# A change to a kernel

A Trainium2 kernel in Tile. Each change is traced through the code before it is run; then its result is given, and at the end why.

## The inputs

From the reference program:

~~~python
kernel_name = 'mk_gnn_ffn_d1_gnn_r8_6b59af'
~~~

The reference program's inputs, by name, type and shape:

~~~text
x: float32 [1250, 512]
src: int32 [20000]
dst: int32 [20000]
L0_gnn_Wq: float32 [512, 2048]
L0_gnn_bq: float32 [2048]
L0_gnn_Wk: float32 [512, 2048]
L0_gnn_bk: float32 [2048]
L0_gnn_Wv: float32 [512, 2048]
L0_gnn_bv: float32 [2048]
L0_gnn_Wskip: float32 [512, 2048]
L0_gnn_bskip: float32 [2048]
L0_gnn_Wlin: float32 [2048, 512]
L0_gnn_blin: float32 [512]
L0_gnn_gamma: float32 [512]
L0_gnn_beta: float32 [512]
L0_ffn_and_w1: float32 [160, 160]
L0_ffn_and_b1: float32 [160]
L0_ffn_and_w2: float32 [160, 160]
L0_ffn_and_b2: float32 [160]
L0_ffn_or_w1: float32 [160, 160]
L0_ffn_or_b1: float32 [160]
L0_ffn_or_w2: float32 [160, 160]
L0_ffn_or_b2: float32 [160]
L0_ffn_xor_w1: float32 [160, 160]
L0_ffn_xor_b1: float32 [160]
L0_ffn_xor_w2: float32 [160, 160]
L0_ffn_xor_b2: float32 [160]
~~~

## The kernel

This version passes the check below. Parts that the changes do not touch are left out, as marked.

~~~python
from contextlib import ExitStack
import concourse.bass as bass
import concourse.tile as tile
from concourse import mybir
from concourse._compat import with_exitstack
F = mybir.dt.float32
R = mybir.dt.float32r
H = mybir.dt.float16
B = mybir.dt.bfloat16
I = mybir.dt.int32
AF = mybir.ActivationFunctionType
OP = mybir.AluOpType
AX = mybir.AxisListType
N, D, NH, HC, E = 1250, 512, 4, 2048, 20000
KC = D // 128
TN = 125
NT = N // TN
GD = 8
EW = 128
NB = E // EW
NC, CN, CG = 4, 313, 44
NG = NC * CG
NQ = NG // 4
NS = NG * GD
NU = NS // 128
PAIRS = [(0,)] + [(t, t + 1) for t in range(1, NU, 2)]
EPS = 1e-5
BIG = 1e30
ROUND = float(1.5 * 2 ** 23)
def rows(ap, offset, pattern):
    return bass.AP(tensor=ap.tensor, offset=ap.offset + offset, ap=pattern)
@with_exitstack
def graph_ffn(ctx, tc, x, src, dst, WqT, WkT, WvT, WskT, Wlin, bias4, blin,
# ... lines 34 to 36 left out
    const = ctx.enter_context(tc.tile_pool(name="const", bufs=1))
    dram = ctx.enter_context(tc.tile_pool(name="dram", bufs=1, space=bass.MemoryType.DRAM))
    PS = bass.MemoryType.PSUM
    def copy_act(o, i, **k):
        act.activation(o, i, AF.Identity, **k)
    def mm3(o, lh, ll, rh, rl, first, last):
        pe.matmul(o, lh, rh, start=first, stop=False)
        pe.matmul(o, lh, rl, start=False, stop=False)
        pe.matmul(o, ll, rh, start=False, stop=last)
    table = dram.tile([N, 2 * D], H, name="table")
    dstp = dram.tile([NB + 2, EW], I, name="dstp")
    srcp = dram.tile([NB + 2, EW], I, name="srcp")
    pd = dram.tile([10, 128], F, name="pd")
    bnd = dram.tile([2, 256], F, name="bnd")
    reld = dram.tile([2, 128, EW], H, name="reld")
    psp = ctx.enter_context(ExitStack())
    ps = psp.enter_context(tc.tile_pool(name="ps", bufs=1, space=PS))
    m16 = ctx.enter_context(tc.tile_pool(name="m16", bufs=1, side="right"))
    mhi = m16.tile([128, KC, NH + 1, D], H, name="mhi")
    mlo = m16.tile([128, KC, NH + 1, D], H, name="mlo")
    warm = mlo[:, 0, 0, :]
    dve.memset(warm, 0.0)
    pw = ps.tile([128, D], F, name="b6")
    for k in range(8):
        pe.matmul(pw, warm[:, :128], warm, start=True, stop=True)
    idxT = const.tile([128, 256], I, name="idxT")
    jp = idxT[:, :128]
    pool.iota(jp, pattern=[[1, 128]], base=0, channel_multiplier=-1)
    identf = const.tile([128, 128], F, name="identf")
    dve.tensor_scalar(identf, jp, 0.0, None, op0=OP.is_equal)
    identh = const.tile([128, 128], H, name="identh")
    dve.tensor_scalar(identh, jp, 0.0, None, op0=OP.is_equal)
    pid = const.tile([128, 1], I, name="pid")
    pool.iota(pid, pattern=[[1, 1]], base=0, channel_multiplier=1)
    t8 = const.tile([128, 2], I, name="t8")
    dve.tensor_scalar(t8[:, 0:1], pid, 2, 7, op0=OP.logical_shift_right, op1=OP.bitwise_and)
    dve.tensor_scalar(t8[:, 1:2], pid, 3, None, op0=OP.bitwise_and)
    drow = const.tile([128, 1], F, name="drow")
    dve.tensor_copy(drow, t8[:, 0:1])
    hcol = const.tile([128, 1], F, name="hcol")
    dve.tensor_copy(hcol, t8[:, 1:2])
    h4 = const.tile([128, NH], F, name="h4")
    pool.iota(h4, pattern=[[1, NH]], base=0, channel_multiplier=0, allow_small_or_imprecise_dtypes=True)
    hmask = const.tile([128, NH], F, name="hmask")
    dve.tensor_scalar(hmask, h4, hcol, None, op0=OP.is_equal)
    s32 = const.tile([128, 4], I, name="s32")
    dve.tensor_scalar(s32[:, 0:1], pid, 31, None, op0=OP.bitwise_and)
    dve.tensor_scalar(s32[:, 1:2], pid, 5, None, op0=OP.logical_shift_right)
    s32f = const.tile([128, 2], F, name="s32f")
    dve.tensor_copy(s32f, s32[:, :2])
    selq = const.tile([128, 128], F, name="selq")
    pool.iota(selq, pattern=[[1, 32], [0, NH]], base=0, channel_multiplier=0, allow_small_or_imprecise_dtypes=True)
    dve.tensor_scalar(selq, selq, s32f[:, 0:1], None, op0=OP.is_equal)
    blk = const.tile([128, 4], F, name="blk")
    dve.tensor_scalar(blk, h4, s32f[:, 1:2], None, op0=OP.is_equal)
    zer = const.tile([128, 16], F, name="zer")
    dve.memset(zer, 0.0)
    g8 = const.tile([128, 2], F, name="g8")
    pool.iota(g8, pattern=[[128 * GD, 2]], base=0, channel_multiplier=GD, allow_small_or_imprecise_dtypes=True)
    d8 = const.tile([128, GD], F, name="d8")
    pool.iota(d8, pattern=[[1, GD]], base=0, channel_multiplier=0, allow_small_or_imprecise_dtypes=True)
    nthr = const.tile([128, 10], F, name="nthr")
    pool.iota(nthr, pattern=[[128, 10]], base=0, channel_multiplier=1, allow_small_or_imprecise_dtypes=True)
    w16 = const.tile([128, 4, 16], F, name="w16")
    pool.iota(w16, pattern=[[0, 4], [1, 16]], base=-16, channel_multiplier=0, allow_small_or_imprecise_dtypes=True)
    i16 = const.tile([128, 16], F, name="i16")
    pool.iota(i16, pattern=[[1, 16]], base=0, channel_multiplier=0, allow_small_or_imprecise_dtypes=True)
    gam = const.tile([128, D], F, name="gam")
    bet = const.tile([128, D], F, name="bet")
    w2b = const.tile([128, 480], F, name="w2b")
    b2b = const.tile([128, 2, 3], F, name="b2b")
    w18 = const.tile([18, 480], R, name="w18")
    bvW = const.tile([128, D], F, name="bvW")
    c0b = const.tile([128, D], F, name="c0b")
    slot = const.tile([128, 3, 16], F, name="slot")
    sloti = const.tile([128, 2, 16], I, name="sloti")
    seen = const.tile([1, 1], I, name="seen")
    sbT = const.tile([128, 4, NU], F, name="sbT")
    nrm = const.tile([128, NH, 2, 3], F, name="nrm")
    nrv = const.tile([128, 3, NH, 2], F, name="nrv")
    scA = const.tile([128, 2, NH], F, name="scA")
    scM = const.tile([128, 2, NH + 1], F, name="scM")
    scB = const.tile([128, 4, NH], F, name="scB")
    scR = const.tile([128, 3], F, name="scR")
    scO = const.tile([128, 2], F, name="scO")
    scZ = const.tile([128, NH], F, name="scZ")
    ubs = const.tile([128, KC, NH], F, name="ubs")
    bqk = const.tile([128, NH], F, name="bqk")
    XN = {c: const.tile([128, 2 * KC, 256], H, name=f"xn{c}") for c in range(2)}
    XV = {}
    a16p = ctx.enter_context(ExitStack())
    a16 = a16p.enter_context(tc.tile_pool(name="a16", bufs=1, side="right"))
    ahi = a16.tile([128, KC, NH, D], H, name="ahi")
    alo = a16.tile([128, KC, NH, D], H, name="alo")
    wb16 = a16.tile([128, KC, 2, NH], H, name="wb16")
    stg = ctx.enter_context(ExitStack())
    st = stg.enter_context(tc.tile_pool(name="st", bufs=4, side="left"))
    s1p = stg.enter_context(ExitStack())
    s1 = s1p.enter_context(tc.tile_pool(name="s1", bufs=1, side="left"))
    ones = st.tile([128, 128], F, name="ones", bufs=1)
    dve.memset(ones, 1.0)
    def bank(k, shape, dt=F):
        return ps.tile(shape, dt, name=f"b{k}" if k < 7 else "misc")
    squares = []
    nraw = [0]
    def raw_tile():
        nraw[0] += 1
        k = nraw[0] % 5
        if k < 2:
            return XN[k].bitcast(F).rearrange("p a (b c) -> p (a b) c", c=128).rearrange("p (t k) c -> p t (k c)", t=2)
        return st.tile([128, 2, D], F, name="raw", bufs=3)
    def load_pair(w, r0, side, sq, bias=(), diag=None):
        raw = raw_tile()
# ... lines 150 to 154 left out
        hi = st.tile([128, 2, D], R, name=side + "hi")
        lo = st.tile([128, 2, D], R, name=side + "lo")
# ... lines 157 to 162 left out
    def square():
        while squares:
            raw, sq = squares.pop(0)
            jk = st.tile([128, 2 * D], B, name="jk", bufs=1)
            act.activation(jk, raw.rearrange("p t d -> p (t d)"), AF.Square, accum_out=sq)
    bqs = st.tile([128, NH, KC, 16], R, name="bqs", bufs=1)
    bks = st.tile([128, NH, KC, 16], R, name="bks", bufs=1)
    blr = st.tile([1, D], F, name="blr", bufs=1)
    pool.dma_start(blr, blin)
    brow = s1.tile([64, 128], F, name="pk")
    pool.dma_start(brow, bias4)
    last = s1.tile([1, NB], I, name="last")
    pool.dma_start(last, rows(dst, EW - 1, [[E, 1], [EW, NB]]))
    NPAD = (NB + 2) * EW - E
    pool.dma_start(dstp.rearrange("(o a) b -> o (a b)", o=1)[:, :E], dst.rearrange("(o a) -> o a", o=1))
    pool.dma_start(srcp.rearrange("(o a) b -> o (a b)", o=1)[:, :E], src.rearrange("(o a) -> o a", o=1))
    padi = s1.tile([1, 2, 2 * EW], I, name="cur")
    pool.memset(padi[:, 0], 2000)
    pool.memset(padi[:, 1], 0)
    for k, e in enumerate((dstp, srcp)):
        pool.dma_start(e.rearrange("(o a) b -> o (a b)", o=1)[:, E:], padi[:, k, :NPAD])
    pcol = bank(7, [128, 64])
    pe.transpose(pcol, brow, identf[:64, :64])
    colf = s1.tile([128, 4, NH, KC], F, name="colf")
    dve.tensor_copy(colf.rearrange("p a b c -> p (a b c)"), pcol)
    zb = s1.tile([128, NH * KC * 16], F, name="oth")
# ... lines 189 to 195 left out
    def bias_sum(acc, raw, v, h, c):
        for t in range(2):
            b = colf[:, v, h, c + t:c + t + 1]
            if h == c == t == 0:
                dve.tensor_scalar(acc, raw[:, t], b, None, op0=OP.mult)
            else:
                dve.scalar_tensor_tensor(acc, raw[:, t], b, acc, op0=OP.mult, op1=OP.add)
    bsq = s1.tile([128, 3, NH, KC], F, name="bsq")
# ... lines 204 to 208 left out
    bqc = s1.tile([128, NH], F, name="bqc")
    dve.tensor_reduce(bqc, bsq[:, 2], axis=AX.X, op=OP.add)
    def bound(dst, k, a, b):
        t = s1.tile([128, 4], F, name="bnd", bufs=2)
        ti = t.bitcast(I)
        dve.tensor_mul(t[:, 0:1], a, b)
        dve.tensor_scalar(t[:, 0:1], t[:, 0:1], 1e-30, 1e30, op0=OP.max, op1=OP.min)
        dve.tensor_scalar(ti[:, 1:2], ti[:, 0:1], 23, None, op0=OP.logical_shift_right)
        dve.tensor_scalar(ti[:, 1:2], ti[:, 1:2], 129.0, None, op0=OP.add)
        di = dst.bitcast(I)
        dve.tensor_scalar(di[:, 1, k:k + 1], ti[:, 1:2], 1, 23, op0=OP.logical_shift_right,
                          op1=OP.logical_shift_left)
        dve.tensor_scalar(di[:, 0, k:k + 1], di[:, 1, k:k + 1], -1.0, float((254 + 15) << 23), op0=OP.mult,
                          op1=OP.add)
    def sums(src_, n, k=7):
        p = bank(k, [128, n])
        pe.matmul(p, ones, src_, start=True, stop=True)
        return p
    def newton(v, y, a):
        dve.tensor_scalar(y.bitcast(I), v.bitcast(I), -0.5, float(0x5F3759DF), op0=OP.mult, op1=OP.add)
        c = 1.0
        for _ in range(3):
            if v.shape[-1] == 1:
                dve.scalar_tensor_tensor(a, y, v, y, op0=OP.mult, op1=OP.mult)
            else:
                dve.tensor_mul(a, y, y)
                dve.tensor_mul(a, a, v)
            dve.scalar_tensor_tensor(y, a, 3.0 * c * c, y, op0=OP.subtract, op1=OP.mult)
            c *= -2.0 * c * c
        return 1.0 / c
    def norm_in():
        XS = {}
        def load(b):
            if b < NT // 2:
                XS[b] = s1.tile([TN, 2, D], F, name="xs", bufs=2)
                pool.dma_start(XS[b], x[2 * b * TN:2 * (b + 1) * TN, :].rearrange("(t p) d -> p t d", p=TN))
# ... lines 245 to 247 left out
        for b in range(NT // 2):
            mv = s1.tile([TN, 2, 2], F, name="mv", bufs=2)
            nr = s1.tile([TN, 3, 2], F, name="nr", bufs=2)
            xs = XS.pop(b)
            for k in range(2):
                bs = s1.tile([TN, 6], F, name="bs", bufs=2)
# ... lines 254 to 261 left out
            pk = s1.tile([TN, 2, 2, D], H, name="pk")
# ... lines 263 to 269 left out
    def plan():
        g16 = s1.tile([128, 128], F, name="g16")
        pool.iota(g16, pattern=[[1, 16], [0, GD]], base=0, channel_multiplier=0, allow_small_or_imprecise_dtypes=True)
        gq = s1.tile([128, 3], I, name="gq")
# ... lines 274 to 276 left out
        gf = s1.tile([128, 3], F, name="gf")
        dve.tensor_copy(gf, gq)
        dve.tensor_scalar(g16, g16, gf[:, 0:1], None, op0=OP.is_equal)
        gm = s1.tile([128, 8], F, name="gm")
        dve.tensor_scalar(gm, d8, gf[:, 1:2], None, op0=OP.is_equal)
        ck = s1.tile([NC * GD, 8], F, name="ck")
        cki = s1.tile([NC * GD, 2], I, name="cki")
# ... lines 284 to 290 left out
        cn = s1.tile([NC, 1], F, name="cn")
        dve.tensor_scalar(cn, pid[:NC, :], float(CN), None, op0=OP.mult)
        dm = s1.tile([128, GD], F, name="dm")
        dve.tensor_scalar(dm, d8, gf[:, 2:3], None, op0=OP.is_equal)
        lastf = s1.tile([1, NB], F, name="junk")
        dve.tensor_copy(lastf, last)
        pb = bank(6, [128, NB])
        pe.matmul(pb, ones[:1, :], lastf, start=True, stop=True)
        lb = s1.tile([128, NB], H, name="lb")
        copy_act(lb, pb)
        junk = s1.tile([128, NB], F, name="junk")
        yield
        def count(o, e, thr):
            w = e.shape[-1]
            dve.scalar_tensor_tensor(junk[:, :w], e, thr, one_w[:, :w], op0=OP.is_lt, op1=OP.mult, accum_out=o)
        one_w = s1.tile([128, NB], B, name="one_w")
        dve.memset(one_w, 1.0)
        pc = s1.tile([128, 2, 10], F, name="pc")
# ... lines 309 to 312 left out
        pi = s1.tile([128, 10], I, name="pi")
        dve.tensor_copy(pi, pc[:, 0])
        pw = s1.tile([128, 10, EW], I, name="wi")
# ... lines 316 to 327 left out
        pn = s1.tile([NC * GD, 5, w], F, name="wi")
# ... lines 329 to 336 left out
        dve.scalar_tensor_tensor(pn[:, 4, :], pn[:, 1, :], float(EW), pn[:, 0, :], op0=OP.subtract, op1=OP.is_le)
        pt = bank(6, [NC, w])
        pe.matmul(pt, ck[:, 4:8], pn[:, 4, :], start=True, stop=True)
        dve.tensor_add(nx, pt, io)
# ... lines 341 to 343 left out
        cu = s1.tile([NC, CG + 1], F, name="cu")
# ... lines 345 to 351 left out
        bn = s1.tile([NC, 2, CG], F, name="bn")
# ... lines 353 to 356 left out
        bc = s1.tile([128, 2, 2], F, name="bc")
# ... lines 358 to 360 left out
        bi = s1.tile([128, 2], I, name="bi")
        dve.tensor_copy(bi, bc[:, 0, :])
        wp = s1.tile([128, 2], F, name="wp")
# ... lines 364 to 368 left out
        ci = s1.tile([128, 2], I, name="ci")
        dve.tensor_copy(ci, wp)
        wi = s1.tile([128, 2, 2, EW], I, name="wi")
# ... lines 372 to 377 left out
        rel = s1.tile([128, 2, EW], H, name="rel")
# ... lines 379 to 381 left out
        ge = s1.tile([128, 2, EW], H, name="ge")
        dve.tensor_scalar(ge, rel, 0.0, None, op0=OP.is_ge)
        cs = s1.tile([128, 2], F, name="cs")
# ... lines 385 to 388 left out
        fl = s1.tile([128, 1], F, name="fl")
# ... lines 390 to 397 left out
        v8 = s1.tile([128, GD], F, name="v8", bufs=2)
        sl = s1.tile([128, 2, 2, GD], F, name="sl")
# ... lines 400 to 407 left out
        def to_slots(v, n, k0):
            mv = s1.tile([128, 2, n, 8, GD], F, name=f"mv{n}")
            for g in range(2):
                dve.tensor_tensor(mv[:, g], v[:, g, :, None, :].to_broadcast([128, n, 8, GD]),
                                  gm[:, None, :, None].to_broadcast([128, n, 8, GD]), op=OP.mult)
            p = bank(6, [128, 2, n, 8, GD])
            for g in range(2):
                pe.matmul(p[:, g].rearrange("p k t d -> p (k t d)"), g16, mv[:, g].rearrange("p k t d -> p (k t d)"),
                          start=True, stop=True)
            for g in range(2):
                dve.tensor_tensor(mv[:, g], p[:, g], dm[:, None, None, :].to_broadcast([128, n, 8, GD]), op=OP.mult)
                dve.tensor_reduce(slot[:, k0:k0 + n, 8 * g:8 * g + 8], mv[:, g], axis=AX.X, op=OP.add)
# ... lines 420 to 422 left out
        srch = s1.tile([128, 2, EW], H, name="srch")
        copy_act(srch, wi[:, :, 1, :])
        pt = bank(6, [128, 2, 128], H)
        for g in range(2):
            pe.transpose(pt[:, g, :], srch[:, g, :], identh)
        copy_act(idxT, pt.rearrange("p a b -> p (a b)"))
        yield
        ct = s1.tile([128, 2, 1, GD], F, name="ct")
# ... lines 431 to 438 left out
    def ffn_weights():
        w1r = s1.tile([18, 480], F, name="pk")
        for k in range(3):
            pool.dma_start(w1r[6 * k:6 * k + 6, :], w1e)
        pool.dma_start(gam, rows(gamma, 0, [[0, 128], [1, D]]))
        pool.dma_start(bet, rows(beta, 0, [[0, 128], [1, D]]))
        pool.dma_start(w2b, rows(w2c, 0, [[0, 128], [1, 480]]))
        for r in range(2):
            pool.dma_start(b2b[:, r, :], rows(b2c, 0, [[0, 128], [1, 3]]))
        yield
        yield
        yield
        yield
        hi = s1.tile([18, 480], R, name="xs", bufs=2)
        dve.tensor_copy(hi, w1r)
        lo = s1.tile([18, 480], F, name="xs", bufs=2)
        dve.tensor_sub(lo, w1r, hi.bitcast(F))
        pm = s1.tile([18, 3], F, name="pm")
        dve.tensor_copy(pm[:, 0:1], pid[:18, :])
        dve.tensor_scalar(pm[:, 1:2], pm[:, 0:1], 5.5, None, op0=OP.is_gt)
        dve.tensor_scalar(pm[:, 2:3], pm[:, 0:1], 11.5, None, op0=OP.is_lt)
        dve.tensor_mul(pm[:, 0:1], pm[:, 1:2], pm[:, 2:3])
        dve.tensor_scalar(pm[:, 1:2], pm[:, 0:1], -1.0, 1.0, op0=OP.mult, op1=OP.add)
        hm = w1r
        dve.tensor_scalar(hm, hi.bitcast(F), pm[:, 1:2], None, op0=OP.mult)
        dve.scalar_tensor_tensor(w18, lo, pm[:, 0:1], hm, op0=OP.mult, op1=OP.add)
        yield
    def scales_a(pub):
        rw = st.tile([16, D], F, name="raw", bufs=3)
        copy_act(rw, pub)
        pt = bank(7, [128, KC, 16])
        for i in range(KC):
            pe.transpose(pt[:, i, :], rw[:, i * 128:(i + 1) * 128], identf[:16, :16])
        b = s1.tile([128, 2, KC, NH], F, name="bcol")
        for k in range(2):
            dve.tensor_reduce(b[:, k], pt[:, :, 8 * k:8 * k + 8].rearrange("p i (h l) -> p i h l", l=2), axis=AX.X, op=OP.add)
        for k, c in enumerate((2.0 ** -5, 2.0 ** -3, 8.0)):
            dve.tensor_scalar(scB[:, k], scA[:, 0], c, None, op0=OP.mult)
        dve.tensor_scalar(scB[:, 3], scA[:, 1], 2.0 ** -18 / float(D) ** 0.5, None, op0=OP.mult)
        def each(k):
            return scB[:, None, k].to_broadcast([128, KC, NH])
        dve.tensor_mul(ubs, b[:, 0], each(0))
        dve.tensor_mul(b[:, 1], b[:, 1], each(1))
        dve.tensor_copy(wb16[:, :, 0, :], b[:, 1])
        dve.tensor_sub(wb16[:, :, 1, :], b[:, 1], wb16[:, :, 0, :])
        t = s1.tile([128, NH], F, name="hm")
        dve.tensor_mul(t, scB[:, 3], hmask)
        dve.tensor_reduce(scR[:, 0:1], t, axis=AX.X, op=OP.add)
        dve.tensor_scalar(scR[:, 1:2], scR[:, 0:1], -1.0, None, op0=OP.mult)
        pq = sums(bqc, NH)
        dve.tensor_mul(bqk, pq, scB[:, 2])
    def chain(*gs):
        for g in gs:
            yield from g
    plan_work = chain(plan())
    norm_work = chain(norm_in(), ffn_weights())
    def advance(g, n=1):
        for _ in range(n):
            next(g, None)
    def evac(hi, lo, p, s):
        copy_act(hi, p, scale=s)
        dve.scalar_tensor_tensor(lo, p, s, hi, op0=OP.mult, op1=OP.subtract)
    LP, MV, MW, MS = {}, {}, {}, {}
    def load_a(u):
        h, c2 = divmod(u, 2)
        r0 = h * D + c2 * 256
        LP[u] = (load_pair(WqT, r0, "L", nrm[:, h, 0, c2:c2 + 1]), load_pair(WkT, r0, "R", nrm[:, h, 1, c2:c2 + 1]))
    def load_first():
        raw = [raw_tile() for _ in range(2)]
        pr = [[st.tile([128, 2, D], R, name=side + k) for k in ("hi", "lo")] for side in "LR"]
        for t in range(2):
            for r, (hi, lo), w in zip(raw, pr, (WqT, WkT)):
                sp.dma_start(r[:, t], w[128 * t:128 * t + 128, :])
                copy_act(hi[:, t], r[:, t])
                dve.tensor_sub(lo[:, t], r[:, t], hi[:, t].bitcast(F))
        for k in range(2):
            squares.append((raw[k], nrm[:, 0, k, 0:1]))
        LP[0] = pr
    def load_v(h, c2):
        r0 = h * D + c2 * 256
        MV[h, c2] = load_pair(WvT, r0, "L", nrv[:, 0, h, c2:c2 + 1])
        MW[h, c2] = load_pair(Wlin, r0, "R", nrv[:, 1, h, c2:c2 + 1],
                              [(bvW, 2, h, 2 * c2), (c0b, 3, h, 2 * c2)], 2 * c2 if h == 0 else None)
    def load_s(h, c2):
        MS[h, c2] = load_pair(WskT, h * D + c2 * 256, "L", nrv[:, 2, h, c2:c2 + 1])
    load_first()
    load_a(1)
    square()
    pub = bank(5, [16, D])
    nb = 0
    for h in range(NH):
        pa = [bank((nb + i) % 5, [128, D]) for i in range(KC)]
        nb += KC
        for c2 in range(2):
            u = 2 * h + c2
            if u + 2 < 2 * NH:
                load_a(u + 2)
            else:
                load_v(0, u + 2 - 2 * NH)
            if u >= 2 * NH - 2:
                square()
            (qh, ql), (kh, kl) = LP.pop(u)
            for c in range(2):
                cc = 2 * c2 + c
                f, e = (h == 0 and cc == 0), (h == NH - 1 and cc == KC - 1)
                if cc == KC - 1:
                  with tc.high_priority(offset=150):
                    p = sums(nrm[:, h].rearrange("p a b -> p (a b)"), 6)
                    n2 = s1.tile([128, 2], F, name="n2", bufs=2)
                    dve.tensor_reduce(n2, p.rearrange("p (a b) -> p a b", b=3), axis=AX.X, op=OP.add)
                    bound(scA, h, n2[:, 0:1], n2[:, 1:2])
                for i in range(KC):
                    s = slice(i * 128, (i + 1) * 128)
                    mm3(pa[i], qh[:, c, s], ql[:, c, s], kh[:, c], kl[:, c], cc == 0, cc == KC - 1)
                pe.matmul(pub, bqs[:, h, cc, :], kh[:, c], start=f, stop=False)
                pe.matmul(pub, bqs[:, h, cc, :], kl[:, c], start=False, stop=False)
                pe.matmul(pub, bks[:, h, cc, :], qh[:, c], start=False, stop=False)
                pe.matmul(pub, bks[:, h, cc, :], ql[:, c], start=False, stop=e)
                if cc == KC - 1:
                  with tc.high_priority(offset=150):
                    for i in range(KC):
                        evac(ahi[:, i, h, :], alo[:, i, h, :], pa[i], scA[:, 0, h:h + 1])
                if c == 1:
                    square()
                advance(norm_work)
                advance(plan_work, 4)
    advance(norm_work)
    scales_a(pub)
    psk = [bank(2 + i, [128, D]) for i in range(KC)]
    nb = 0
    for h in range(NH):
        pairs = [MV.pop((h, k)) for k in range(2)], [MW.pop((h, k)) for k in range(2)]
        V = [(a[:, c], b[:, c]) for a, b in pairs[0] for c in range(2)]
        W = [(a[:, c], b[:, c]) for a, b in pairs[1] for c in range(2)]
        for i in range(KC):
            if i % 2 == 0:
                load_s(h, i // 2)
            if i == 3:
                square()
            s = slice(i * 128, (i + 1) * 128)
            if i == 0:
              with tc.high_priority(offset=150):
                pn = bank((0, 1, 7)[nb % 3], [128, 2, 2])
                nb += 1
                for k in range(2):
                    pe.matmul(pn[:, k], ones, nrv[:, k, h, :], start=True, stop=True)
                n2 = s1.tile([128, 2], F, name="n2", bufs=2)
                dve.tensor_reduce(n2, pn, axis=AX.X, op=OP.add)
                bound(scM, h, n2[:, 0:1], n2[:, 1:2])
            p = bank((0, 1, 7)[nb % 3], [128, D])
            nb += 1
            for c in range(KC):
                mm3(p, V[c][0][:, s], V[c][1][:, s], W[c][0], W[c][1], c == 0, c == KC - 1)
            with tc.high_priority(offset=150):
                evac(mhi[:, i, h, :], mlo[:, i, h, :], p, scM[:, 0, h:h + 1])
            advance(norm_work)
            advance(plan_work, 4)
        for c2 in range(2):
            if h + 1 < NH:
                load_v(h + 1, c2)
                square()
            sh, sl = MS.pop((h, c2))
            for c in range(2):
                cc = 2 * c2 + c
                f, e = (h == 0 and cc == 0), (h == NH - 1 and cc == KC - 1)
                for i in range(KC):
                    s = slice(i * 128, (i + 1) * 128)
                    mm3(psk[i], sh[:, c, s], sl[:, c, s], W[cc][0], W[cc][1], f, e)
                advance(plan_work, 4)
    advance(norm_work, 1000)
    advance(plan_work, 1000)
    pn = bank((0, 1, 7)[nb % 3], [128, 2, 2 * NH])
    nb += 1
    for k in range(2):
        pe.matmul(pn[:, k], ones, nrv[:, 1 + k].rearrange("p h b -> p (h b)"), start=True, stop=True)
    n2 = s1.tile([128, 2], F, name="n2", bufs=2)
    dve.tensor_reduce(n2, pn, axis=AX.X, op=OP.add)
    bound(scM, NH, n2[:, 0:1], n2[:, 1:2])
    bm = s1.tile([128, 4], F, name="bm")
    dve.tensor_reduce(bm[:, 0:1], scM[:, 1], axis=AX.X, op=OP.max)
    dve.tensor_reduce(bm[:, 1:2], scM[:, 0], axis=AX.X, op=OP.min)
    dve.tensor_copy(scO[:, 0:1], bm[:, 1:2])
    dve.tensor_scalar(scO[:, 1:2], bm[:, 0:1], 2.0 ** -23, None, op0=OP.mult)
    zz = s1.tile([128, NH], F, name="hm")
    dve.tensor_scalar(zz, scM[:, 0, :NH], bm[:, 0:1], 2.0 ** -3, op0=OP.mult, op1=OP.mult)
    dve.tensor_mul(zz, zz, hmask)
    dve.tensor_reduce(scR[:, 2:3], zz, axis=AX.X, op=OP.add)
    dve.tensor_scalar(scZ, scM[:, 1, :NH], bm[:, 1:2], 2.0 ** -27, op0=OP.mult, op1=OP.mult)
    dve.tensor_scalar(gam, gam, -1.0 / 8192, None, op0=OP.mult)
    s1p.close()
    def load_xn(T, xg):
        pool.indirect_dma_start(out=xg, out_offset=None, in_=table,
                                in_offset=bass.IndirectOffsetOnAxis(ap=sloti[:, 0, T:T + 1], axis=0))
        sp.dma_start_transpose(XV[T], xg)
    def views(c):
        for k, T in enumerate(PAIRS[c]):
            XV[T] = XN[c][:, :, 128 * k:128 * k + 128]
    for c in range(2):
        xg = st.tile([128, 2, 2 * D], H, name="raw", bufs=3)
        views(c)
        for k, T in enumerate(PAIRS[c]):
            load_xn(T, xg[:, k])
    for i in range(KC):
        evac(mhi[:, i, NH, :], mlo[:, i, NH, :], psk[i], scO[:, 0:1])
    pool.tensor_add(c0b[:1], c0b[:1], blr)
    for k, o in enumerate((bvW, c0b)):
        p = bank(6 + k, [128, D])
        pe.matmul(p, ones, o, start=True, stop=True)
        copy_act(o, p)
    stg.close()
    gp = ExitStack()
    gs = gp.enter_context(tc.tile_pool(name="gs", bufs=2, side="left"))
    UT, X, XT, SP_, MK, PP, RDN, PT, ZS, ZT, FP = ({} for _ in range(11))
    def qbk(nt, xv):
        p = bank(7, [128, 2, 8])
        for k in range(nt):
            n = slice(128 * k, 128 * k + 128)
            for i in range(KC):
                pe.matmul(p[:, k, :NH], xv[:, KC + i, n], wb16[:, i, 0, :], start=(i == 0), stop=False,
                          skip_group_check=True)
            for i in range(KC):
                pe.matmul(p[:, k, :], xv[:, i, n], wb16[:, i].rearrange("p a b -> p (a b)"),
                          start=False, stop=(i == KC - 1), skip_group_check=True)
        sb = gs.tile([128, 2, 2, NH], F, name="sb", bufs=1)
        copy_act(sb[:, :nt].rearrange("p k a h -> p k (a h)"), p[:, :nt], scale=0.25)
        dve.tensor_add(sb[:, :nt, 0], sb[:, :nt, 0], sb[:, :nt, 1])
        dve.tensor_add(sb[:, :nt, 0], sb[:, :nt, 0], bqk[:, None, :].to_broadcast([128, nt, NH]))
        return sb[:, :nt, 0]
    def u_block(j, h, nt, xv, ut, nb):
        nn = 128 * nt
        p = bank((0, 1, 7)[nb % 3], [128, 256])
        js = slice(j * 128, (j + 1) * 128)
        for i in range(KC):
            mm3(p[:, :nn], ahi[:, i, h, js], alo[:, i, h, js], xv[:, i, :nn], xv[:, KC + i, :nn], i == 0, i == KC - 1)
        tm = gs.tile([128, 256], F, name="tm")
        tv, pv = (a[:, :nn].rearrange("p (t n) -> p t n", n=128) for a in (tm, p))
        kw = dict(scale=2.0 ** -13, bias=ubs[:, j, h:h + 1])
        copy_act(tv, pv, **kw)
        copy_act(ut[:, :nt, j, 0, :, h], pv, **kw)
        dve.tensor_sub(ut[:, :nt, j, 1, :, h], tv, ut[:, :nt, j, 0, :, h])
    def u_work(c):
        t0, nt = PAIRS[c][0], len(PAIRS[c])
        ut = gs.tile([128, 2, KC, 2, 128, NH], H, name="ut")
        for k in range(nt):
            UT[t0 + k] = ut[:, k]
        xv = XN[c]
        for j in range(KC):
            for h in range(NH):
                u_block(j, h, nt, xv, ut, j * NH + h)
                if (j, h) == (1, 0):
                    sb1 = qbk(nt, xv)
                    sbk = gs.tile([128, 4, 2, NH], F, name="sbk", bufs=1)
                    for k in range(nt):
                        dve.tensor_tensor(sbk[:, :, k], sb1[:, None, k].to_broadcast([128, 4, NH]),
                                          blk[:, :, None].to_broadcast([128, 4, NH]), op=OP.mult)
                    p = bank(7, [128, 4, 2, NH])
                    for k in range(nt):
                        pe.matmul(p[:, :, k], selq, sbk[:, :, k], start=True, stop=True)
                    for k in range(nt):
                        dve.tensor_mul(sbk[:, :, k], p[:, :, k], hmask[:, None, :].to_broadcast([128, 4, NH]))
                    dve.tensor_reduce(sbT[:, :, t0:t0 + nt], sbk[:, :, :nt], axis=AX.X, op=OP.add)
                yield
    def gather(q):
        for k in range(4):
            g = 4 * q + k
            X[g] = gs.tile([128, 2 * D], H, name="xe", bufs=12)
            pool.indirect_dma_start(out=X[g], out_offset=None, in_=table,
                                    in_offset=bass.IndirectOffsetOnAxis(ap=idxT[:, g:g + 1], axis=0))
    def xpose(q):
        for k in range(4):
            g = 4 * q + k
            XT[g] = gs.tile([128, 2 * KC, 128], H, name="xt", bufs=8)
            if q >= 40 and k == 3:
                p = bank(g % 2, [128, 2 * KC, 128], H)
                for i in range(2 * KC):
                    pe.transpose(p[:, i], X[g][:, 128 * i:128 * i + 128], identh)
                dve.tensor_copy(XT[g], p)
            else:
                sp.dma_start_transpose(XT[g], X[g])
    def masks(q):
        mk = gs.tile([128, 4, EW], B, name="mk")
        mr = mk.bitcast(H)
        for k in range(4):
            sp.dma_start(mr[:, k, :], rows(reld, 4 * (q + k) * EW, [[EW, 4], [0, 32], [1, EW]]))
        dve.tensor_scalar(mk, mr, drow, -BIG, op0=OP.not_equal, op1=OP.mult)
        for k in range(4):
            MK[q + k] = mk[:, k, :]
    def scores(q):
        p = bank(2 + q % 2, [128, 3, EW])
        SP_[q] = p
        xv = [XT[4 * q + k].rearrange("p (l c) e -> p c l e", l=2) for k in range(4)]
        t, ql = divmod(q, 4)
        def u(k, j, l):
            return UT[t][:, j, l, 32 * ql + GD * k:32 * ql + GD * k + GD, :].rearrange("p n h -> p (n h)")
        def both(j, stop):
            for k in range(4):
                pe.matmul(p[32 * k:32 * k + 32, :2, :], u(k, j, 0), xv[k][:, j], start=(j == 0), stop=stop,
                          skip_group_check=True)
        def high(j):
            for k in range(4):
                pe.matmul(p[32 * k:32 * k + 32, 0, :], u(k, j, 1), xv[k][:, j, 0, :], start=False,
                          stop=False, skip_group_check=True)
        for j in range(KC):
            if j < KC - 1:
                both(j, False)
                high(j)
            else:
                high(j)
                both(j, True)
    def softmax(q):
        p = SP_[q]
        t1 = gs.tile([128, EW], F, name="t1", bufs=1)
        dve.scalar_tensor_tensor(t1, p[:, 0, :], sbT[:, q % 4, q // 4:q // 4 + 1], MK.pop(q), op0=OP.add, op1=OP.add)
        c = gs.tile([128, 4], F, name="c4", bufs=4)
        dve.tensor_tensor_reduce(t1, p[:, 1, :], t1, scale=1.0, scalar=-3e38, op0=OP.add, op1=OP.max,
                                 accum_out=c[:, 0:1])
        dve.tensor_scalar(c[:, 1:2], c[:, 0:1], -BIG / 10, scR[:, 1:2], op0=OP.max, op1=OP.mult)
        PP[q] = gs.tile([128, EW], F, name="pp")
        act.activation(PP[q], t1, AF.Exp, scale=scR[:, 0:1], bias=c[:, 1:2], accum_out=c[:, 2:3])
        dve.tensor_scalar(c[:, 2:3], c[:, 2:3], 0.5, scR[:, 2:3], op0=OP.max, op1=OP.mult)
        dve.reciprocal(c[:, 3:4], c[:, 2:3])
        RDN[q] = c[:, 3:4]
    def ptrans(q):
        p = SP_.pop(q)[:, 2, :]
        pe.transpose(p, PP.pop(q), identf)
        th = gs.tile([128, 128], H, name="th")
        tl = gs.tile([128, 128], H, name="tl")
        copy_act(th, p, scale=4096.0)
        dve.scalar_tensor_tensor(tl, p, 4096.0, th, op0=OP.mult, op1=OP.subtract)
        PT[q] = (th, tl)
    def zsum(q):
        th, tl = PT.pop(q)
        p = bank(4, [128, D])
        xv = [X.pop(4 * q + k) for k in range(4)]
        for s, (w, l) in enumerate(((th, 0), (th, 1), (tl, 0))):
            for k in range(4):
                pe.matmul(p[32 * k:32 * k + 32], w[:, 32 * k:32 * k + 32], xv[k][:, D * l:D * l + D],
                          start=(s == 0), stop=(s == 2), skip_group_check=True)
        ZS[q] = gs.tile([128, D], F, name="zs")
        copy_act(ZS[q], p, scale=RDN.pop(q))
    def ztrans(q):
        p = bank(5, [128, KC, 128])
        zs = ZS.pop(q)
        for i in range(KC):
            pe.transpose(p[:, i, :], zs[:, i * 128:(i + 1) * 128], identf)
        t, ql = divmod(q, 4)
        if ql == 0:
            ZT[t] = (gs.tile([128, KC, 4, 128], H, name="zh"), gs.tile([128, KC, 4, 128], H, name="zl"))
        zh, zl = ZT[t]
        copy_act(zh[:, :, ql, :], p)
        dve.tensor_sub(zl[:, :, ql, :], p, zh[:, :, ql, :])
    def tail_mm(t):
        p = bank(0 if t == NU - 1 else 6, [128, D])
        wide = None
        if t in (NU - 2, NU - 1):
            if t == NU - 2:
                FP["end"] = gs.tile([128, 2, 3, D], F, name="ut")
            wide = FP["end"][:, t - NU + 2]
            first_part(t, wide)
        zh, zl = (z.rearrange("p c g (d h) -> p c (g d) h", h=NH) for z in ZT.pop(t))
        k = 0
        for h in (NH, *range(NH)):
# ... lines 801 to 809 left out
    def norm_col(hx):
        bs = gs.tile([128, 6], F, name="bs2")
        mv = gs.tile([128, 4], F, name="mv2")
        dve.bn_stats(bs, hx)
        dve.bn_aggr(mv[:, :2], bs)
        dve.tensor_scalar(mv[:, 1:2], mv[:, 1:2], EPS, None, op0=OP.add)
        return mv[:, 0:1], mv[:, 2:3], newton(mv[:, 1:2], mv[:, 2:3], mv[:, 3:4])
    def first_part(t, wide):
        if wide is None:
            xt, ha, xd = (gs.tile([128, D], F, name=n, bufs=1) for n in ("xin", "ha", "xd"))
        else:
            xt, ha, xd = (wide[:, k, :] for k in range(3))
        pool.indirect_dma_start(out=xt, out_offset=None, in_=x,
                                in_offset=bass.IndirectOffsetOnAxis(ap=sloti[:, 0, t:t + 1], axis=0))
        dve.scalar_tensor_tensor(ha, bvW, slot[:, 2, t:t + 1], c0b, op0=OP.mult, op1=OP.add)
        pool.tensor_add(xt, xt, bet)
        FP[t] = xt, ha, xd
    def tail_rest(t, p, wide):
        if wide is None:
            first_part(t, None)
        xt, ha, xd = FP.pop(t)
        dve.scalar_tensor_tensor(ha, p, scO[:, 1:2], ha, op0=OP.mult, op1=OP.add)
        yield
        mu, rs, _ = norm_col(ha)
        yield
        dve.scalar_tensor_tensor(ha, ha, mu, gam, op0=OP.subtract, op1=OP.mult)
        dve.scalar_tensor_tensor(ha, ha, rs, xt, op0=OP.mult, op1=OP.add)
        yield
        mu, rs, c = norm_col(ha)
        dve.tensor_scalar(rs, rs, c, None, op0=OP.mult)
        yield
        dve.tensor_scalar(xd, ha, mu, rs, op0=OP.subtract, op1=OP.mult)
        pool.tensor_add(xt, ha, xd)
        bt = gs.tile([128, 4, 16], F, name="bt", bufs=1)
        dve.scalar_tensor_tensor(bt, xd[:, 16:80].rearrange("p (a b) -> p a b", b=16), 0.5, w16, op0=OP.is_gt,
                                 op1=OP.mult)
        fi = gs.tile([128, 4, 4], F, name="fi")
        dve.tensor_reduce(fi[:, 0, :], bt, axis=AX.X, op=OP.min)
        dve.tensor_scalar(fi[:, 1, :], fi[:, 0, :], 0.0, 16.0, op0=OP.is_lt, op1=OP.mult)
        in6 = gs.tile([128, 2, 6], F, name="in6")
        dve.tensor_add(in6[:, :, 0:2], fi[:, 0, :].rearrange("p (b r) -> p r b", r=2),
                       fi[:, 1, :].rearrange("p (b r) -> p r b", r=2))
        dve.tensor_copy(in6[:, :, 2:4], xd[:, None, 2:4].to_broadcast([128, 2, 2]))
        dve.tensor_copy(in6[:, :, 4:5], xd[:, None, 1:2].to_broadcast([128, 2, 1]))
        dve.memset(in6[:, :, 5:6], 1.0)
        inp = gs.tile([128, 2, 3, 6], R, name="inp")
        dve.tensor_copy(inp[:, :, 0:2, :], in6[:, :, None, :].to_broadcast([128, 2, 2, 6]))
        dve.tensor_sub(inp[:, :, 2, :], in6, inp.bitcast(F)[:, :, 0, :])
        yield
        pi = bank(7, [18, 2, 128])
        inf = inp.bitcast(F).rearrange("p r a b -> p r (a b)")
        for r in range(2):
            pe.transpose(pi[:, r, :], inf[:, r, :], identf)
        inT = gs.tile([18, 2, 128], R, name="inT", bufs=1)
        copy_act(inT, pi)
        yield
        y = gs.tile([128, 2, 3], F, name="y")
        scr = gs.tile([128, 160], F, name="scr", bufs=1)
        for r in range(2):
            pf = bank(7 if t < NU - 1 or r else 1, [128, 480])
            pe.matmul(pf, inT[:, r, :], w18, start=True, stop=True)
            for o in range(3):
                dve.scalar_tensor_tensor(scr, pf[:, 160 * o:160 * o + 160], 0.0, w2b[:, 160 * o:160 * o + 160],
                                         op0=OP.max, op1=OP.mult, accum_out=y[:, r, o:o + 1])
            yield
        dve.tensor_add(y, y, b2b)
        w = gs.tile([128, 8], F, name="w8")
        dve.tensor_scalar(w[:, 0:3], xd[:, 1:4], 0.5, None, op0=OP.is_gt)
        dve.tensor_reduce(w[:, 6:7], w[:, 0:3], axis=AX.X, op=OP.max)
        dve.tensor_scalar(w[:, 4:5], w[:, 0:1], -1.0, 1.0, op0=OP.mult, op1=OP.add)
        dve.tensor_mul(w[:, 1:2], w[:, 1:2], w[:, 4:5])
        dve.tensor_sub(w[:, 2:3], w[:, 4:5], w[:, 1:2])
        dve.tensor_scalar(w[:, 5:6], xd[:, 0:1], 0.5, 2.0, op0=OP.is_ge, op1=OP.mult)
        dve.tensor_mul(w[:, 6:7], w[:, 6:7], w[:, 5:6])
        dve.tensor_mul(y, y, w[:, None, 0:3].to_broadcast([128, 2, 3]))
        rs_ = gs.tile([128, 2], F, name="res")
        dve.tensor_reduce(rs_, y, axis=AX.X, op=OP.add)
        dve.tensor_scalar(rs_, rs_, 0.0, 15.0, op0=OP.max, op1=OP.min)
        dve.tensor_scalar(rs_, rs_, ROUND, ROUND, op0=OP.add, op1=OP.subtract)
        yield
        oh = gs.tile([128, 2, 16], F, name="oh")
        for r in range(2):
            dve.tensor_scalar(oh[:, r, :], i16, rs_[:, r:r + 1], w[:, 6:7], op0=OP.is_equal, op1=OP.mult)
        dve.tensor_add(xd[:, 80:112], xd[:, 80:112], oh.rearrange("p a b -> p (a b)"))
        dve.tensor_add(xt[:, 80:112], ha[:, 80:112], xd[:, 80:112])
        pool.indirect_dma_start(out=out, out_offset=bass.IndirectOffsetOnAxis(ap=sloti[:, 1, t:t + 1], axis=0),
                                in_=xt, in_offset=None, bounds_check=N - 1, oob_is_err=False)
        yield
    tails, rests = [], []
    def step(q):
        while q:
            try:
                next(q[0])
                return
            except StopIteration:
                q.pop(0)
    def fill(k, r=0):
        for _ in range(k):
            step(tails)
        for _ in range(r):
            step(rests)
    XN[2] = gs.tile([128, 2 * KC, 256], H, name="xn2", bufs=1)
    def load_pair_xn(c):
        if c > 2:
            XN[c] = XN[c - 3]
        views(c)
        for T in PAIRS[c]:
            load_xn(T, gs.tile([128, 2 * D], H, name="xe", bufs=12))
    uw = u_work(0)
    gather(0)
    advance(uw, 2)
    gather(1)
    xpose(0)
    advance(uw, 100)
    for q in range(NQ + 2):
        c = (q + 4) // 8
        first, end, pace = q in (0, 8 * c - 4), q == 8 * c + 3, 1 if c else 2
        if first and c + 1 < len(PAIRS):
            uw = u_work(c + 1)
        if end and c + 2 < len(PAIRS):
            load_pair_xn(c + 2)
        if True:
            if q + 2 < NQ:
                gather(q + 2)
            if q % 4 == 0 and q < NQ:
                masks(q)
            if q + 1 < NQ:
                xpose(q + 1)
            if 0 < q <= NQ:
                ptrans(q - 1)
        fill(1, 1)
        advance(uw, pace)
        if True:
            if q < NQ:
                scores(q)
                softmax(q)
        fill(2, 1)
        advance(uw, pace)
        if True:
            if 0 < q <= NQ:
                zsum(q - 1)
        fill(2, 1)
        if True:
            if 1 < q:
                ztrans(q - 2)
        if 1 < q and (q - 2) % 4 == 3:
            tails.append(tail_mm((q - 2) // 4))
        if end:
            advance(uw, 100)
    while tails or rests:
        fill(1, 1)
    gp.close()
    found = nc.values_load(seen[0:1, 0:1], min_val=0, max_val=1)
    with tc.If(found == 0):
        with ExitStack() as fb:
            gs = fb.enter_context(tc.tile_pool(name="fs", bufs=1, side="left"))
            CW = (NB + 2) * EW // 128
            ei = gs.tile([128, 2, CW], I, name="ei")
            for k, e in enumerate((dstp, srcp)):
                sp.dma_start(ei[:, k, :], e.rearrange("a b -> (a b)").rearrange("(p c) -> p c", p=128))
            ef = gs.tile([128, 2, CW], F, name="ef")
            dve.tensor_copy(ef, ei)
            io = gs.tile([128, 1280], F, name="io")
            pool.iota(io, pattern=[[1, 1280]], base=0, channel_multiplier=0, allow_small_or_imprecise_dtypes=True)
            xa = gs.tile([TN, NT, 2 * D], H, name="xa")
            for k in range(NT):
                sp.dma_start(xa[:, k, :], table[k * TN:(k + 1) * TN, :])
            cols = ((0, 512), (512, 512), (1024, N - 1024))
            xf = gs.tile([128, 2 * KC, 1280], H, name="xf")
            for t in range(10):
                xg = gs.tile([128, 2 * D], H, name="xg")
                pool.indirect_dma_start(out=xg, out_offset=None, in_=table,
                                        in_offset=bass.IndirectOffsetOnAxis(ap=sloti[:, 0, t:t + 1], axis=0))
                sp.dma_start_transpose(xf[:, :, t * 128:(t + 1) * 128], xg)
            for t in range((N + 127) // 128):
                XV[t] = xf[:, :, t * 128:(t + 1) * 128]
                sbn = qbk(1, xf[:, :, t * 128:(t + 1) * 128])
                ut = gs.tile([128, 1, KC, 2, 128, NH], H, name="ut")
                for j in range(KC):
                    for h in range(NH):
                        u_block(j, h, 1, xf[:, :, t * 128:(t + 1) * 128], ut, h)
                ut = ut[:, 0]
                pn = [bank(k, [128, 512]) for k in range(3)]
                for c in range(CW):
                    os = gs.tile([128, N], B, name="os", bufs=2)
                    dve.tensor_scalar(os, io[:, :N], ef[:, 1, c:c + 1], None, op0=OP.is_equal)
                    od = gs.tile([128, 128], B, name="od", bufs=2)
                    dve.tensor_scalar(od, io[:, t * 128:(t + 1) * 128], ef[:, 0, c:c + 1], None, op0=OP.is_equal)
                    for k, (a, w) in enumerate(cols):
                        pe.matmul(pn[k][:, :w], od, os[:, a:a + w], start=(c == 0), stop=(c == CW - 1))
                cn = gs.tile([128, N], F, name="cn")
                for k, (a, w) in enumerate(cols):
                    copy_act(cn[:, a:a + w], pn[k][:, :w])
                mk = gs.tile([128, N], F, name="mk")
                dve.tensor_scalar(mk, cn, 0.0, -BIG, op0=OP.is_equal, op1=OP.mult)
                dve.tensor_reduce(slot[:, 2, t:t + 1], cn, axis=AX.X, op=OP.max)
                dve.tensor_scalar(slot[:, 2, t:t + 1], slot[:, 2, t:t + 1], 1.0, None, op0=OP.min)
                zh = gs.tile([128, KC, 4, 128], H, name="zh")
                zl = gs.tile([128, KC, 4, 128], H, name="zl")
                ZT[t] = (zh, zl)
                for h in range(NH):
                    s_ = gs.tile([128, N], F, name="s_")
                    for k, (a, w) in enumerate(cols):
                        p = bank(k, [128, 512])
                        for j in range(KC):
                            mm3(p[:, :w], ut[:, j, 0, :, h], ut[:, j, 1, :, h], xf[:, j, a:a + w],
# ... lines 1016 to 1018 left out
                    c = gs.tile([128, 4], F, name="c4")
# ... lines 1020 to 1027 left out
                    dve.tensor_scalar(s_, s_, c[:, 3:4], None, op0=OP.mult)
                    pz = bank(4, [128, D])
                    for k in range(NT):
                        p = bank(7, [TN, 128])
                        pe.transpose(p, s_[:, k * TN:(k + 1) * TN], identf)
                        th = gs.tile([TN, 128], H, name="th", bufs=2)
                        tl = gs.tile([TN, 128], H, name="tl", bufs=2)
# ... lines 1035 to 1037 left out
                    zs = gs.tile([128, D], F, name="zs")
                    copy_act(zs, pz, scale=scZ[:, h:h + 1])
                    pt = bank(5, [128, KC, 128])
                    for i in range(KC):
                        pe.transpose(pt[:, i, :], zs[:, i * 128:(i + 1) * 128], identf)
# ... lines 1043 to 1048 left out
_OUTS = [((N, D), 'float32')]
def kernel(**inputs):
# ... lines 1051 to 1071 left out
    for name, a in feeds.items():
        a = _np.ascontiguousarray(a)
        arrays[f"in_{name}_dram"] = a
        args.append(nc.dram_tensor(f"in_{name}_dram", a.shape, _mybir.dt.from_np(a.dtype), kind="ExternalInput").ap())
    for i, (shape, dtype) in enumerate(_OUTS):
        args.append(nc.dram_tensor(f"out_{i}_dram", shape, _mybir.dt.from_np(_np.dtype(dtype)), kind="ExternalOutput").ap())
# ... lines 1078 to 1082 left out
~~~

## The check

Each version is built for the chip and then run in the instruction-level simulator with its race detector on. The run must end, and the outputs must be finite and agree with the reference within bounds. A version can fail by a data race, a semaphore race, a deadlock, NaN or inf, wrong values, a read of memory that it has not written, or a refusal by the build. The simulator fills memory that was never written with NaN and refuses most reads of bytes that still belong to an earlier tile. Tile gives a tile its slot at its first write; tiles of one tag take their slots in the order in which the code first writes them, while other ready work may be reordered; a deadlock over slots is found when the kernel is built.

## Change 1, to the kernel above

~~~diff
--- before.py
+++ after.py
@@ -527,7 +527,7 @@
     pub = bank(5, [16, D])
     nb = 0
     for h in range(NH):
-        pa = [bank((nb + i) % 5, [128, D]) for i in range(KC)]
+        pa = [bank((0, 1, 2, 3, 4, 7)[(nb + i) % 6], [128, D]) for i in range(KC)]
         nb += KC
         for c2 in range(2):
             u = 2 * h + c2
~~~

### Trace

1. The diff has one hunk, in the first weight loop. `pa = [bank((nb + i) % 5, [128, D]) ...]` becomes `pa = [bank((0, 1, 2, 3, 4, 7)[(nb + i) % 6], [128, D]) ...]`. It touches the PSUM tags b0 to b4 and, through `name=f"b{k}" if k < 7 else "misc"`, the tag misc. Shapes, loop counts and arithmetic stay.

2. PSUM space. Pool `ps` has `bufs=1`, and its tags are b0 to b6 and misc, eight in all. A [128, 512] float32 tile takes 2048 bytes per partition, one bank, and the Trainium skill's PSUM page gives 8 banks of 2 KiB. No tag is added, and misc was already padded to a bank. Space is closed.

3. The rotation by hand, with `nb` = 0, 4, 8, 12 at the four heads:
   - h=0: indices 0, 1, 2, 3, so b0, b1, b2, b3.
   - h=1: indices 4, 5, 0, 1, so b4, misc, b0, b1.
   - h=2: indices 2, 3, 4, 5, so b2, b3, b4, misc.
   - h=3: indices 0, 1, 2, 3, so b0, b1, b2, b3.
   
   No head names a bank twice, and `pub = bank(5, [16, D])` keeps b5 to itself. The accumulation groups of one head therefore stay in separate banks, and `start` clears no other group's bits.

4. Who else takes misc inside this loop? `sums(src_, n, k=7)` calls `bank(k, [128, n])`, and the loop calls `p = sums(nrm[:, h]...., 6)` with the default k=7 whenever `cc == KC - 1`. `plan` uses `bank(6, ...)` in its printed lines. `norm_in` is partly left out, and any bank use in its unseen lines is not needed below.

5. Head h=0, last chunk. `pa` holds b0 to b3 and misc is free of `pa`. `sums` writes misc, `tensor_reduce(n2, p...)` reads it, and it is released. `bound` then fills `scA` column 0, and the four `evac` calls run. This trip completes.

6. Head h=1, first chunk (u=2, cc=0). `mm3(pa[1], ...)` with `first` true is the first write of `pa[1]`, so `pa[1]` takes the only misc slot at this point. Its accessors are the matmuls of cc=0 to 3 and then `evac(ahi[:, 1, 1, :], alo[:, 1, 1, :], pa[1], scA[:, 0, 1:2])`, which reads it twice, by `copy_act` and by `scalar_tensor_tensor`. Release comes after both.

7. Head h=1, last chunk (cc=3). The `sums` call makes a second misc tile `p`, whose first write is `pe.matmul(p, ones, src_, ...)`. With one slot, that write has to follow the release of `pa[1]`, hence follow the evac of `pa[1]`.

8. Does that evac depend on `p`? The operand is `scale=s` with s = `scA[:, 0, h:h + 1]`. It is written by `bound(scA, h, n2[:, 0:1], n2[:, 1:2])`, through `di[:, 0, k:k + 1]`, with k=1. `n2` comes from `dve.tensor_reduce(n2, p.rearrange(...))`. So the evac follows bound, bound follows the reduce, and the reduce follows the matmul into `p`.

9. The loop is closed: matmul into `p` needs the misc slot; the slot needs the evac of `pa[1]`; the evac needs `scA` column 1; that needs `p`. Before the change, h=1 used b4, b0, b1, b2, so misc was not held there.

10. Could `tc.high_priority(offset=150)` put `p` ahead of `pa[1]`? Tiles of one tag are first written in code order, and `mm3` at cc=0 stands three chunks before `sums`. Priority does not swap two first writes of one tag, so no schedule escapes.

11. Remaining places. At h=2, `pa[3]` is misc and the same cycle would recur. `scales_a` asks for `bank(7, ...)` only after the loop, with the `pa` of h=3 not using misc, and the `psk` banks 2 to 5 follow released tiles. Neither adds a separate fault.

12. Weighing: the only fault is the slot cycle at h=1, certain on every order and independent of the data. Being over pool slots, it should surface when the kernel is built, before any simulated access, race or value could. The forecast is a deadlock.

Verdict before the run: it deadlocks (chance of passing: 2 in 100).

### Result

The version deadlocked.

~~~text
DeadlockException: Deadlock detected!
Tile misc_656 (needed by I-657, InstMatmult from kernel.py::225) is waiting for a slot of tag 'misc' (without tag= or offset=, a tile's tag is its name) of pool 'ps' (bufs=1); all of that tag's slots are held by misc_512.
Tile b4_715 (needed by I-735, InstMatmult from kernel.py::43) is waiting for a slot of tag 'b4' (without tag= or offset=, a tile's tag is its name) of pool 'ps' (bufs=1); all of that tag's slots are held by b4_511.
Tile Lhi_972 (needed by I-974, InstActivation from kernel.py::41) is waiting for a slot of tag 'Lhi' (without tag= or offset=, a tile's tag is its name) of pool 'st' (bufs=4); all of that tag's slots are held by Lhi_517, Lhi_619, Lhi_719, Lhi_850.
Tile Rhi_980 (needed by I-982, InstActivation from kernel.py::41) is waiting for a slot of tag 'Rhi' (without tag= or offset=, a tile's tag is its name) of pool 'st' (bufs=4); all of that tag's slots are held by Rhi_522, Rhi_625, Rhi_725, Rhi_855.
Tile b0_966 (needed by I-992, InstMatmult from kernel.py::43) is waiting for a slot of tag 'b0' (without tag= or offset=, a tile's tag is its name) of pool 'ps' (bufs=1); all of that tag's slots are held by b0_513.
Tile b1_967 (needed by I-995, InstMatmult from kernel.py::43) is waiting for a slot of tag 'b1' (without tag= or offset=, a tile's tag is its name) of pool 'ps' (bufs=1); all of that tag's slots are held by b1_514.
Tile b2_968 (needed by I-998, InstMatmult from kernel.py::43) is waiting for a slot of tag 'b2' (without tag= or offset=, a tile's tag is its name) of pool 'ps' (bufs=1); all of that tag's slots are held by b2_713.
Tile b3_969 (needed by I-1001, InstMatmult from kernel.py::43) is waiting for a slot of tag 'b3' (without tag= or offset=, a tile's tag is its name) of pool 'ps' (bufs=1); all of that tag's slots are held by b3_714.
[cut]
~~~

## Trying a fix

Steps 6 to 9 found this. `misc_656`, needed by I-657 at line 225, is the tile of `sums`; its holder `misc_512` is `pa[1]` of h=1. The waits on b0 to b4, `Lhi` and `Rhi` follow. The loop's `sums` needs a bank outside the six: b6, as b5 accumulates `pub`.

~~~diff
--- before.py
+++ after.py
@@ -544,5 +544,5 @@
                 if cc == KC - 1:
                   with tc.high_priority(offset=150):
-                    p = sums(nrm[:, h].rearrange("p a b -> p (a b)"), 6)
+                    p = sums(nrm[:, h].rearrange("p a b -> p (a b)"), 6, 6)
                     n2 = s1.tile([128, 2], F, name="n2", bufs=2)
                     dve.tensor_reduce(n2, p.rearrange("p (a b) -> p a b", b=3), axis=AX.X, op=OP.add)
~~~

The norm sums no longer ask for the slot that `pa` holds, so `scA` can be written and the evacuation can release misc at h=1 and h=2. No tag is added and PSUM stays at eight banks. The new risk is b6, shared with `plan`: its printed tiles there need nothing from `pa`, but a left-out misc tile in `plan` could close another cycle. A pass is likely. Chance of passing: 85 in 100.

The patched version passed the check.

The run confirms the cure: `pa` keeps its six banks, misc among them, and the norm sums get their slot in b6 without waiting for the evacuation that needs their result. Nothing is undone. Given up is b6 as a tag apart from these sums: they now take turns with the tiles of `plan` there. The run shows no cycle through left-out lines; the patched version was not run on a chip.

## Why change 1 failed

The deciding rule is one slot per tag and no reuse before the last reader: it comes from `bufs=1` of pool `ps` and from the message. With one slot, no access to a tile may therefore need a value made in a later tile of the same tag. Before the change `(nb + i) % 5` kept every `pa` tile in b0 to b4, so the default `k=7` of `sums` could not meet one.

On a chip. The build stops while the instructions are being ordered, so no program exists and nothing reaches a chip.

The trace in hindsight. Steps 6 to 9 decide the case and hold. The result agrees with step 10 on priority. The recurrence at h=2 in step 11 was never reached by the failing build, so that run does not show it; the patched version still places `pa[3]` in misc there and passes, since the sums now use b6. Step 4 left the unseen lines of `norm_in` open, and nothing in the finding rests on them.

To carry over. When a change moves a long-lived PSUM tile onto a tag with `bufs=1`, list every other tile of that tag that the code writes first during that tile's life, those that a helper takes by a default argument included. Then check whether any later access to the moved tile needs a value computed from one of them.
